# Softmax normalisation moved from the attention matrix to the output: reciprocals turned by TensorE, transposed copies shared between ScalarE and VectorE

A Trainium2 kernel in raw Bass, reviewed for correctness before it was run.

## The reference

~~~python
import numpy as np
import jax
import jax.numpy as jnp
def _softmax(x, axis=-1):
    return jax.nn.softmax(x, axis=axis)
def _gelu(x):
    return jax.nn.gelu(x, approximate=True)
def _silu(x):
    return jax.nn.silu(x)
def _sigmoid(x):
    return jax.nn.sigmoid(x)
def _layernorm(x, axis=-1, eps=1e-05):
    m = jnp.mean(x, axis=axis, keepdims=True)
    v = jnp.var(x, axis=axis, keepdims=True)
    return (x - m) / jnp.sqrt(v + eps)
def _scatter_add(tgt, idx, src, axis=0):
    return tgt.at[idx].add(src)
def _segment_sum(src, seg, n):
    return jax.ops.segment_sum(src, seg, n)
kernel_name = 'mk_conv_seq_d1_conv_nchw256_r4_248427'
def setup_inputs(seed: int=0):
    np.random.seed(seed)
    _w = jnp.asarray
    def _rec_inputs():
        import jax
        import jax.numpy as jnp
        _gk = jax.random.key(seed)
        x = 7.22e-05 + 1 * jax.random.normal(jax.random.fold_in(_gk, 1), (8, 64, 16, 16), jnp.float32)
        return x
    x = _rec_inputs()
    def _L0_conv_setup():
        import jax, jax.numpy as jnp
        import numpy as np
        EPS = 1e-05
        GROUPS = 32
        def group_norm(x, w, b):
            B, C, H, W = x.shape
            g = GROUPS
            xr = x.reshape(B, g, C // g, H * W)
            mean = xr.mean(axis=(2, 3), keepdims=True)
            var = xr.var(axis=(2, 3), keepdims=True)
            h = ((xr - mean) / jnp.sqrt(var + EPS)).reshape(B, C, H, W)
            return h * w[None, :, None, None] + b[None, :, None, None]
        key = jax.random.key(seed)
        ks = jax.random.split(key, 7)
        B, C, H, W = (8, 64, 16, 16)
        d = C // 8
        x = jax.random.normal(ks[0], (B, C, H, W), dtype=jnp.float32)
        norm_w = 1.0 + 0.1 * jax.random.normal(ks[1], (C,), dtype=jnp.float32)
        norm_b = 0.1 * jax.random.normal(ks[2], (C,), dtype=jnp.float32)
        s = 1.0 / np.sqrt(C)
        Wq = jax.random.normal(ks[3], (d, C), dtype=jnp.float32) * s
        Wk = jax.random.normal(ks[4], (d, C), dtype=jnp.float32) * s
        Wv = jax.random.normal(ks[5], (C, C), dtype=jnp.float32) * s
        Wproj = jax.random.normal(ks[6], (C, C), dtype=jnp.float32) * s
        gamma = jnp.full((1,), 0.5, dtype=jnp.float32)
        return {'x': x, 'norm_w': norm_w, 'norm_b': norm_b, 'Wq': Wq, 'Wk': Wk, 'Wv': Wv, 'Wproj': Wproj, 'gamma': gamma}
    _L0_conv_all = _L0_conv_setup()
    _L0_conv_in = {k: v for k, v in _L0_conv_all.items() if k in ('norm_w', 'norm_b', 'Wq', 'Wk', 'Wv', 'Wproj', 'gamma')}
    del _L0_conv_all
    return {'x': x, 'L0_conv_norm_w': _L0_conv_in['norm_w'], 'L0_conv_norm_b': _L0_conv_in['norm_b'], 'L0_conv_Wq': _L0_conv_in['Wq'], 'L0_conv_Wk': _L0_conv_in['Wk'], 'L0_conv_Wv': _L0_conv_in['Wv'], 'L0_conv_Wproj': _L0_conv_in['Wproj'], 'L0_conv_gamma': _L0_conv_in['gamma']}
def reference(x, L0_conv_norm_w, L0_conv_norm_b, L0_conv_Wq, L0_conv_Wk, L0_conv_Wv, L0_conv_Wproj, L0_conv_gamma):
    import jax
    import jax.numpy as jnp
    def _L0_conv_ref(x, norm_w, norm_b, Wq, Wk, Wv, Wproj, gamma):
        import jax, jax.numpy as jnp
        import numpy as np
        EPS = 1e-05
        GROUPS = 32
        def group_norm(x, w, b):
            B, C, H, W = x.shape
            g = GROUPS
            xr = x.reshape(B, g, C // g, H * W)
            mean = xr.mean(axis=(2, 3), keepdims=True)
            var = xr.var(axis=(2, 3), keepdims=True)
            h = ((xr - mean) / jnp.sqrt(var + EPS)).reshape(B, C, H, W)
            return h * w[None, :, None, None] + b[None, :, None, None]
        B, C, H, W = x.shape
        N = H * W
        h = group_norm(x, norm_w, norm_b)
        hf = h.reshape(B, C, N)
        d = Wq.shape[0]
        q = jnp.einsum('dc,bcn->bnd', Wq, hf)
        k = jnp.einsum('dc,bcn->bdn', Wk, hf)
        v = jnp.einsum('oc,bcn->bno', Wv, hf)
        scale = d ** (-0.5)
        attn = jax.nn.softmax(jnp.einsum('bnd,bdm->bnm', q, k) * scale, axis=-1)
        out = jnp.einsum('bnm,bmo->bno', attn, v)
        out = out.transpose(0, 2, 1).reshape(B, C, H, W)
        proj = jnp.einsum('oc,bchw->bohw', Wproj, out)
        return x + gamma[0] * proj
    def _gn(v, G=32, eps=1e-05):
        B_, C_, H_, W_ = v.shape
        g = v.reshape(B_, G, C_ // G, H_, W_)
        m = jnp.mean(g, axis=(2, 3, 4), keepdims=True)
        s = jnp.var(g, axis=(2, 3, 4), keepdims=True)
        return ((g - m) / jnp.sqrt(s + eps)).reshape(v.shape)
    def _ln_c(v, eps=1e-06):
        m = jnp.mean(v, axis=1, keepdims=True)
        s = jnp.var(v, axis=1, keepdims=True)
        return (v - m) / jnp.sqrt(s + eps)
    def _ln_t(v, eps=1e-05):
        m = jnp.mean(v, axis=-1, keepdims=True)
        s = jnp.var(v, axis=-1, keepdims=True)
        return (v - m) / jnp.sqrt(s + eps)
    def _to_tokens(v):
        B_, C_, H_, W_ = v.shape
        return v.reshape(B_, C_, H_ * W_).transpose(0, 2, 1)
    def _from_tokens(t, like):
        B_, C_, H_, W_ = like.shape
        return t.transpose(0, 2, 1).reshape(B_, C_, H_, W_)
    x = _L0_conv_ref(x, L0_conv_norm_w, L0_conv_norm_b, L0_conv_Wq, L0_conv_Wk, L0_conv_Wv, L0_conv_Wproj, L0_conv_gamma)
    return x
_drawn_inputs = setup_inputs
def setup_inputs(seed=0):
    import zlib
    import numpy as np
    out = dict(_drawn_inputs(seed))
    spreads = {}
    factors = {'L0_conv_norm_w': 2.878}
    for name, (base, spread) in spreads.items():
        noise = np.random.default_rng([zlib.crc32(name.encode()), seed]).standard_normal(out[name].shape)
        drawn = base * np.exp(spread * noise) if base else spread * noise
        out[name] = jnp.asarray(drawn.astype(out[name].dtype))
    for name, factor in factors.items():
        out[name] = (out[name] * factor).astype(out[name].dtype)
    return out
~~~

## The kernel before

This version passed the check below.

~~~python
from contextlib import ExitStack
import concourse.bass as bass
from concourse import mybir
ALU = mybir.AluOpType
ACT = mybir.ActivationFunctionType
AX_X = mybir.AxisListType.X
F32 = mybir.dt.float32
F32R = mybir.dt.float32r
BF16 = mybir.dt.bfloat16
B, C, HH, WW = 8, 64, 16, 16
N = HH * WW
GROUPS = 32
CPG = C // GROUPS
D = C // 8
EPS = 1e-5
SCALE = float(D) ** -0.5
P = 128
PAIRS = B // 2
QUADS = B // 4
PARTS = 4
ROWS = PARTS * D
NH = N // P
NORM_W, NORM_B, GAMMA, QMASK, KMASK = range(5)
WQ = KMASK + 1
WK = WQ + 2 * ROWS
WV = WK + 2 * ROWS
WPROJ = WV + P
PACK_COLS = WPROJ + P
WARM = (3968, 640, 1536, 512, 1024)
def build_attention(nc, x, pack, out):
    x_pairs = x.rearrange("(j s) c n -> j (s c) n", s=2)
    out_pairs = out.rearrange("(j s) c n -> j (s c) n", s=2)
    with ExitStack() as ctx:
        def sb(name, shape, dt=F32):
            return ctx.enter_context(nc.sbuf_tensor(name, shape, dt))
        def bank(name):
            return ctx.enter_context(nc.psum_tensor(name, [P, 512], F32))
        def sem(name):
            return ctx.enter_context(nc.semaphore(name))
        X = sb("X", [P, PAIRS, N])
        par = sb("par", [P, PACK_COLS])
        zeros = sb("zeros", [P, 512], BF16)
        neg_half_g = sb("neg_half_g", [P, P])
        ident = sb("ident", [P, P])
        exponent = sb("exponent", [P, 2])
        warm_exp = sb("warm_exp", [P, 1])
        stats = sb("stats", [P, PAIRS, 6])
        mv = sb("mv", [P, PAIRS, 2])
        dev = sb("dev", [P, PAIRS])
        dev2 = sb("dev2", [P, PAIRS])
        var = sb("var", [P, PAIRS])
        negm_w = sb("negm_w", [P, PAIRS])
        rstd = sb("rstd", [P, PAIRS])
        mul = sb("mul", [P, PAIRS])
        add = sb("add", [P, PAIRS])
        H = sb("H", [P, PAIRS, N])
        WU = sb("WU", [P, P])
        QKhi = sb("QKhi", [P, QUADS, 2 * N], F32R)
        Qs = sb("Qs", [P, QUADS, N], F32R)
        Ks = sb("Ks", [P, QUADS, N], F32R)
        WQS = sb("WQS", [P, 2 * ROWS])
        U = sb("U", [P, PAIRS, NH, P])
        negmax = sb("negmax", [P, B, NH])
        den = sb("den", [P, B, NH])
        rec = sb("rec", [P, B, NH])
        E = sb("E", [P, B, NH, N])
        A = sb("A", [P, B, NH, N])
        AT = sb("AT", [P, B, NH, N])
        Y = sb("Y", [P, PAIRS, N])
        bank_t = [bank("t0"), bank("t1")]
        bank_q, bank_k = bank_t
        bank_s = [bank(f"s{i}") for i in range(4)]
        bank_u = bank("bank_u")
        bank_o = bank("bank_o")
        bank_gn = [bank_s[3], bank_s[2]]
        bank_m = bank_o
        last = PAIRS - 1
        outputs = [(p, slice(0, N), (bank_o, bank_u)[p % 2]) for p in range(last)]
        outputs += [(last, slice(0, P), bank_u), (last, slice(P, N), bank_o)]
        x_in = [sem(f"x_in{j}") for j in range(PAIRS)]
        par_in = sem("par_in")
        zeros_set, neg_g_set, ident_set = sem("zeros_set"), sem("neg_g_set"), sem("ident_set")
        exponent_set, wq_scaled, pool_chain = sem("exponent_set"), sem("wq_scaled"), sem("pool_chain")
        stats_done, mv_done, group_stats = sem("stats_done"), sem("mv_done"), sem("group_stats")
        dev_done, dev2_done, var_done, negm_w_done = sem("dev_done"), sem("dev2_done"), sem("var_done"), sem("negm_w_done")
        rstd_done, mul_done, add_done = sem("rstd_done"), sem("mul_done"), sem("add_done")
        h_dve, h_act = sem("h_dve"), sem("h_act")
        wu_ready, wu_kept = sem("wu_ready"), sem("wu_kept")
        qk_ready, qk_high, qk_stacked = sem("qk_ready"), sem("qk_high"), sem("qk_stacked")
        u_ready, u_kept = sem("u_ready"), sem("u_kept")
        s_ready, max_done, exp_done = sem("s_ready"), sem("max_done"), sem("exp_done")
        rec_done, normed = sem("rec_done"), sem("normed")
        turned, at_even, at_odd = sem("turned"), sem("at_even"), sem("at_odd")
        pv_ready = sem("pv_ready")
        y_done, y_out = sem("y_done"), sem("y_out")
        block = ctx.enter_context(nc.Block())
        @block.sync
        def _(sp):
            for j in (0, 2):
                sp.dma_start(X[:, j, :], x_pairs[j]).then_inc(x_in[j], 16)
            for j in range(last):
                sp.wait_ge(y_done, j + 1)
                sp.dma_start(out_pairs[j], Y[:, j, :]).then_inc(y_out, 16)
            for h in range(NH):
                tokens = slice(h * P, (h + 1) * P)
                sp.wait_ge(y_done, PAIRS + h)
                sp.dma_start(out_pairs[last][:, tokens], Y[:, last, tokens]).then_inc(y_out, 16)
            sp.wait_ge(y_out, 16 * (last + NH))
        @block.gpsimd
        def _(pool):
            nc.gpsimd.memset(ident[:], 0.0).then_inc(pool_chain, 1)
            nc.gpsimd.memset(neg_half_g[:], -1.0 / CPG).then_inc(pool_chain, 1)
            pool.wait_ge(pool_chain, 1)
            nc.gpsimd.affine_select(out=ident[:], in_=ident[:], compare_op=ALU.not_equal, fill=1.0, base=0,
                                    pattern=[[-1, P]], channel_multiplier=1).then_inc(ident_set, 1)
            blocks = neg_half_g[:].rearrange("p (g c) -> p g c", c=CPG)
            pool.wait_ge(pool_chain, 2)
            nc.gpsimd.affine_select(out=blocks, in_=blocks, compare_op=ALU.is_ge, fill=0.0, base=0,
                                    pattern=[[-CPG, P // CPG], [0, CPG]], channel_multiplier=1).then_inc(pool_chain, 1)
            pool.wait_ge(pool_chain, 3)
            nc.gpsimd.affine_select(out=blocks, in_=blocks, compare_op=ALU.is_ge, fill=0.0, base=CPG - 1,
                                    pattern=[[CPG, P // CPG], [0, CPG]], channel_multiplier=-1).then_inc(neg_g_set, 1)
            nc.gpsimd.memset(exponent[:], -0.5).then_inc(exponent_set, 1)
            pool.wait_ge(par_in, 16)
            nc.gpsimd.tensor_scalar(WQS[:], par[:, WQ:WQ + 2 * ROWS], SCALE, None, ALU.mult).then_inc(wq_scaled, 1)
            pool.wait_ge(exponent_set, 1)
            for q in range(QUADS):
                two = slice(2 * q, 2 * q + 2)
                pool.wait_ge(var_done, q + 1)
                nc.gpsimd.tensor_tensor(rstd[:, two], var[:, two], exponent[:], ALU.pow).then_inc(rstd_done, 1)
        @block.scalar
        def _(act):
            for j in (1, 3):
                act.dma_start(X[:, j, :], x_pairs[j]).then_inc(x_in[j], 16)
            act.dma_start(par[:], pack).then_inc(par_in, 16)
            act.wait_ge(zeros_set, 1)
            nc.scalar.activation(warm_exp[:], zeros[:, 0:1], ACT.Exp)
            def keep_high(q, t):
                act.wait_ge(qk_ready, 2 * q + t + 1)
                nc.scalar.copy(QKhi[:, q, t * N:(t + 1) * N], (bank_q, bank_k)[t][:, 0:N]).then_inc(qk_high, 1)
            def norm_odd(q):
                j = 2 * q + 1
                act.wait_ge(mul_done, q + 1)
                act.wait_ge(add_done, 2 * q + 1)
                act.wait_ge(x_in[j], 16)
                nc.scalar.activation(H[:, j, :], X[:, j, :], ACT.Identity, bias=add[:, j:j + 1],
                                     scale=mul[:, j:j + 1]).then_inc(h_act, 1)
            def keep_u(q):
                act.wait_ge(u_ready, q + 1)
                nc.scalar.copy(U[:, 2 * q:2 * q + 2, :, :].rearrange("p j h c -> p (j h c)"), bank_u[:]).then_inc(u_kept, 1)
            def exps(b):
                act.wait_ge(max_done, b + 1)
                for h in range(NH):
                    nc.scalar.activation(E[:, b, h, :], bank_s[b % 4][:, h * N:(h + 1) * N], ACT.Exp,
                                         bias=negmax[:, b, h:h + 1], accum_out=den[:, b, h:h + 1]).then_inc(exp_done, 1)
            def keep_turned(b):
                act.wait_ge(turned, b + 1)
                nc.scalar.copy(AT[:, b, :, :].rearrange("p m n -> p (m n)"),
                               bank_t[b % 2][:]).then_inc((at_even, at_odd)[b % 2], 1)
            def keep_wu():
                act.wait_ge(wu_ready, 1)
                nc.scalar.activation(WU[:], bank_m[:, 0:P], ACT.Copy,
                                     scale=par[:, GAMMA:GAMMA + 1]).then_inc(wu_kept, 1)
            norm_odd(0)
            keep_wu()
            norm_odd(1)
            keep_high(0, 0)
            keep_high(0, 1)
            keep_u(0)
            keep_high(1, 0)
            exps(0)
            keep_high(1, 1)
            exps(1)
            keep_u(1)
            for b in range(2, B):
                exps(b)
                keep_turned(b - 2)
            keep_turned(B - 2)
        @block.vector
        def _(dve):
            nc.vector.memset(zeros[:], 0.0).then_inc(zeros_set, 1)
            def channel_stats(q):
                for j in (2 * q, 2 * q + 1):
                    dve.wait_ge(x_in[j], 16)
                    nc.vector.bn_stats(stats[:, j, :], X[:, j, :]).then_inc(stats_done, 1)
                for j in (2 * q, 2 * q + 1):
                    dve.wait_ge(stats_done, j + 1)
                    nc.vector.bn_aggr(mv[:, j, :], stats[:, j, :]).then_inc(mv_done, 1)
            def group_var(q):
                two = slice(2 * q, 2 * q + 2)
                dve.wait_ge(group_stats, q + 1)
                neg = bank_gn[q][:, 0:4].rearrange("p (j t) -> p t j", t=2)
                nc.vector.tensor_tensor(dev[:, two], neg[:, 0, :], mv[:, two, 0], ALU.add).then_inc(dev_done, 1)
                dve.wait_ge(dev_done, q + 1)
                nc.vector.tensor_tensor(dev2[:, two], dev[:, two], dev[:, two], ALU.mult).then_inc(dev2_done, 1)
                dve.wait_ge(dev2_done, q + 1)
                nc.vector.scalar_tensor_tensor(out=var[:, two], in0=dev2[:, two], scalar=EPS, in1=neg[:, 1, :],
                                               op0=ALU.add, op1=ALU.subtract).then_inc(var_done, 1)
                if q == 0:
                    dve.wait_ge(par_in, 16)
                nc.vector.tensor_scalar(negm_w[:, two], neg[:, 0, :], par[:, NORM_W:NORM_W + 1], None,
                                        ALU.mult).then_inc(negm_w_done, 1)
            def affine(q):
                j = 2 * q
                dve.wait_ge(rstd_done, q + 1)
                nc.vector.tensor_scalar(mul[:, j:j + 2], rstd[:, j:j + 2], par[:, NORM_W:NORM_W + 1], None,
                                        ALU.mult).then_inc(mul_done, 1)
                dve.wait_ge(negm_w_done, q + 1)
                for i in (1, 0):
                    nc.vector.tensor_scalar(add[:, j + i:j + i + 1], negm_w[:, j + i:j + i + 1],
                                            rstd[:, j + i:j + i + 1], par[:, NORM_B:NORM_B + 1], ALU.mult,
                                            ALU.add).then_inc(add_done, 1)
                dve.wait_ge(mul_done, q + 1)
                dve.wait_ge(add_done, 2 * q + 2)
                nc.vector.tensor_scalar(H[:, j, :], X[:, j, :], mul[:, j:j + 1], add[:, j:j + 1], ALU.mult,
                                        ALU.add).then_inc(h_dve, 1)
            def stack(q):
                for t, (dst, src, mask) in enumerate(((Qs, bank_q, QMASK), (Ks, bank_k, KMASK))):
                    dve.wait_ge(qk_high, 2 * q + t + 1)
                    nc.vector.scalar_tensor_tensor(out=dst[:, q, :], in0=QKhi[:, q, t * N:(t + 1) * N].bitcast(F32),
                                                   scalar=par[:, mask:mask + 1], in1=src[:, 0:N],
                                                   op0=ALU.mult, op1=ALU.add).then_inc(qk_stacked, 1)
            def row_max(b):
                dve.wait_ge(s_ready, b + 1)
                nc.vector.tensor_reduce(negmax[:, b, :], bank_s[b % 4][:].rearrange("p (h m) -> p h m", h=NH),
                                        AX_X, ALU.max, negate=True).then_inc(max_done, 1)
            def reciprocal(b):
                dve.wait_ge(exp_done, NH * (b + 1))
                nc.vector.reciprocal(rec[:, b, :], den[:, b, :]).then_inc(rec_done, 1)
            def normalize(b):
                dve.wait_ge(rec_done, b + 1)
                for h in range(NH):
                    nc.vector.tensor_scalar(A[:, b, h, :], E[:, b, h, :], rec[:, b, h:h + 1], None,
                                            ALU.mult).then_inc(normed, 1)
            def keep_turned(b):
                dve.wait_ge(turned, b + 1)
                nc.vector.tensor_copy(AT[:, b, :, :].rearrange("p m n -> p (m n)"), bank_t[b % 2][:]).then_inc(at_odd, 1)
            def residual(n):
                p, tokens, bank = outputs[n]
                dve.wait_ge(pv_ready, n + 1)
                nc.vector.tensor_tensor(Y[:, p, tokens], bank[:, tokens], X[:, p, tokens],
                                        ALU.add).then_inc(y_done, 1)
            channel_stats(0)
            channel_stats(1)
            group_var(0)
            group_var(1)
            affine(0)
            affine(1)
            stack(0)
            row_max(0)
            row_max(1)
            stack(1)
            for b in range(B):
                reciprocal(b)
                if b + 2 < B:
                    row_max(b + 2)
                normalize(b)
                if b % 2 == 1 and b >= 5:
                    residual(b // 2 - 2)
            residual(last - 1)
            keep_turned(B - 1)
            for h in range(NH):
                residual(last + h)
        @block.tensor
        def _(pe):
            pe.wait_ge(zeros_set, 1)
            def keep_warm(stage, bank):
                left = WARM[stage]
                while left > 0:
                    n = min(left, 512)
                    nc.tensor.matmul(bank[:, 0:n], zeros[:, 0:P], zeros[:, 0:n], start=True, stop=True)
                    left -= n
            def weights_u():
                pe.wait_ge(par_in, 16)
                nc.tensor.matmul(bank_m[:, 0:P], par[:, WV:WV + P], par[:, WPROJ:WPROJ + P], start=True,
                                 stop=True).then_inc(wu_ready, 1)
            def group_stats_of(q):
                if q == 0:
                    pe.wait_ge(neg_g_set, 1)
                pe.wait_ge(mv_done, 2 * q + 2)
                nc.tensor.matmul(bank_gn[q][:, 0:4], neg_half_g[:],
                                 mv[:, 2 * q:2 * q + 2, :].rearrange("p j t -> p (j t)"), start=True,
                                 stop=True).then_inc(group_stats, 1)
            def project_qk(q):
                if q == 0:
                    pe.wait_ge(wq_scaled, 1)
                pe.wait_ge(h_dve, q + 1)
                pe.wait_ge(h_act, q + 1)
                if q >= 1:
                    pe.wait_ge(qk_stacked, 2 * q)
                for dst, w in ((bank_q, WQS[:]), (bank_k, par[:, WK:WK + 2 * ROWS])):
                    for i, j in enumerate((2 * q, 2 * q + 1)):
                        mm = nc.tensor.matmul(dst[2 * ROWS * i:2 * ROWS * (i + 1), 0:N], w, H[:, j, :], start=True, stop=True)
                    mm.then_inc(qk_ready, 1)
            def project_u(q):
                if q == 0:
                    pe.wait_ge(wu_kept, 1)
                else:
                    pe.wait_ge(u_kept, q)
                for i, j in enumerate((2 * q, 2 * q + 1)):
                    for h in range(NH):
                        k = (i * NH + h) * P
                        mm = nc.tensor.matmul(bank_u[:, k:k + P], H[:, j, h * P:(h + 1) * P], WU[:], start=True,
                                              stop=True)
                mm.then_inc(u_ready, 1)
            def scores_by_query(p):
                if p % 2 == 0:
                    pe.wait_ge(qk_stacked, p + 2)
                for b in (2 * p, 2 * p + 1):
                    if p >= 2:
                        pe.wait_ge(exp_done, NH * (b - 3))
                    r = ROWS * (b % 4)
                    for h in range(NH):
                        mm = nc.tensor.matmul(bank_s[b % 4][:, h * N:(h + 1) * N],
                                              Qs[r:r + ROWS, b // 4, h * P:(h + 1) * P], Ks[r:r + ROWS, b // 4, :],
                                              start=True, stop=True)
                    mm.then_inc(s_ready, 1)
            def turn_attention(b):
                if b == 0:
                    pe.wait_ge(ident_set, 1)
                    pe.wait_ge(qk_stacked, 2 * QUADS)
                if b >= 2:
                    pe.wait_ge((at_even, at_odd)[b % 2], b // 2)
                for h in range(NH):
                    pe.wait_ge(normed, NH * b + h + 1)
                    for m in range(NH):
                        mm = nc.tensor.transpose(bank_t[b % 2][:, m * N + h * P:m * N + (h + 1) * P],
                                                 A[:, b, h, m * P:(m + 1) * P], ident[:])
                mm.then_inc(turned, 1)
            def weigh_values(n):
                p, tokens, bank = outputs[n]
                pe.wait_ge(at_even, p + 1)
                pe.wait_ge(at_odd, p + 1)
                if p % 2 == 0:
                    pe.wait_ge(u_kept, p // 2 + 1)
                if n == 0:
                    pe.wait_ge(wu_kept, 1)
                if n == 1:
                    pe.wait_ge(u_kept, QUADS)
                if n >= 2:
                    pe.wait_ge(y_done, n - 1)
                for m in range(NH):
                    for i in range(2):
                        mm = nc.tensor.matmul(bank[i * C:(i + 1) * C, tokens], U[:, p, m, i * C:(i + 1) * C],
                                              AT[:, 2 * p + i, m, tokens], start=(m == 0), stop=(m == NH - 1))
                mm.then_inc(pv_ready, 1)
            keep_warm(0, bank_s[0])
            group_stats_of(0)
            keep_warm(1, bank_s[0])
            group_stats_of(1)
            keep_warm(2, bank_s[0])
            weights_u()
            project_qk(0)
            project_u(0)
            keep_warm(3, bank_s[0])
            scores_by_query(0)
            project_qk(1)
            project_u(1)
            scores_by_query(1)
            for p in range(PAIRS):
                if p + 2 < PAIRS:
                    scores_by_query(p + 2)
                turn_attention(2 * p)
                if p >= 1:
                    weigh_values(p - 1)
                turn_attention(2 * p + 1)
            for h in range(NH):
                weigh_values(last + h)
def pack_parameters(norm_w, norm_b, Wq, Wk, Wv, Wproj, gamma, np):
    pack = np.zeros((P, PACK_COLS), np.float32)
    part = (np.arange(P) % ROWS) // D
    pack[:, QMASK] = np.where(part >= 2, -1.0, 0.0)
    pack[:, KMASK] = np.where(part % 2 == 1, -1.0, 0.0)
    for s in range(2):
        rows = slice(s * C, (s + 1) * C)
        pack[rows, NORM_W], pack[rows, NORM_B] = norm_w, norm_b
        for part in range(PARTS):
            k = s * ROWS + part * D
            pack[rows, WQ + k:WQ + k + D] = Wq.T
            pack[rows, WK + k:WK + k + D] = Wk.T
        pack[rows, WV + s * C:WV + (s + 1) * C] = Wv
        pack[rows, WPROJ + s * C:WPROJ + (s + 1) * C] = Wproj.T
    pack[:, GAMMA] = gamma[0]
    return pack
def kernel(x, L0_conv_norm_w, L0_conv_norm_b, L0_conv_Wq, L0_conv_Wk, L0_conv_Wv, L0_conv_Wproj, L0_conv_gamma):
    import numpy as np
    import concourse.bacc as bacc
    from concourse.bass_utils import run_bass_kernel_spmd
    x = np.ascontiguousarray(x).reshape(B, C, N)
    pack = pack_parameters(*(np.asarray(v) for v in (L0_conv_norm_w, L0_conv_norm_b, L0_conv_Wq, L0_conv_Wk,
                                                      L0_conv_Wv, L0_conv_Wproj, L0_conv_gamma)), np)
    nc = bacc.Bacc("TRN2", target_bir_lowering=False, num_devices=1)
    arrays = {"x_dram": x, "pack_dram": pack}
    args = [nc.dram_tensor(name, v.shape, F32, kind="ExternalInput").ap() for name, v in arrays.items()]
    out = nc.dram_tensor("out_dram", (B, C, N), F32, kind="ExternalOutput").ap()
    build_attention(nc, *args, out)
    got = run_bass_kernel_spmd(nc, [arrays], core_ids=[0])
    return got.results[0]["out_dram"].reshape(B, C, HH, WW)
~~~

## The change

The change stops normalising the 256×256 attention matrix on VectorE. TensorE transposes the raw exponentials, weighs the values with them, and the result is multiplied afterwards by the reciprocal row sums. Those reciprocals are laid along the free axis by a matmul of a broadcast `rec` column against `ident`, into the unused upper half of the output bank, and ScalarE copies them to `share`. The change relieves VectorE of two wide multiplies per batch, and VectorE now makes three of the eight PSUM copies, listed in `COPIED_BY_DVE`.

~~~diff
--- before.py
+++ after.py
@@ -26,8 +26,9 @@
 WV = WK + 2 * ROWS
 WPROJ = WV + P
 PACK_COLS = WPROJ + P
 WARM = (3968, 640, 1536, 512, 1024)
+COPIED_BY_DVE = (2, 5, 7)
 def build_attention(nc, x, pack, out):
     x_pairs = x.rearrange("(j s) c n -> j (s c) n", s=2)
     out_pairs = out.rearrange("(j s) c n -> j (s c) n", s=2)
     with ExitStack() as ctx:
@@ -63,10 +64,11 @@
         negmax = sb("negmax", [P, B, NH])
         den = sb("den", [P, B, NH])
         rec = sb("rec", [P, B, NH])
         E = sb("E", [P, B, NH, N])
-        A = sb("A", [P, B, NH, N])
-        AT = sb("AT", [P, B, NH, N])
+        ET = sb("ET", [P, B, NH, N])
+        share = sb("share", [P, PAIRS, N])
+        O = sb("O", [P, PAIRS, N])
         Y = sb("Y", [P, PAIRS, N])
         bank_t = [bank("t0"), bank("t1")]
         bank_q, bank_k = bank_t
         bank_s = [bank(f"s{i}") for i in range(4)]
@@ -88,10 +90,10 @@
         wu_ready, wu_kept = sem("wu_ready"), sem("wu_kept")
         qk_ready, qk_high, qk_stacked = sem("qk_ready"), sem("qk_high"), sem("qk_stacked")
         u_ready, u_kept = sem("u_ready"), sem("u_kept")
         s_ready, max_done, exp_done = sem("s_ready"), sem("max_done"), sem("exp_done")
-        rec_done, normed = sem("rec_done"), sem("normed")
-        turned, at_even, at_odd = sem("turned"), sem("at_even"), sem("at_odd")
+        rec_done, rec_turned, share_kept, scaled = sem("rec_done"), sem("rec_turned"), sem("share_kept"), sem("scaled")
+        turned, et_even, et_odd = sem("turned"), sem("et_even"), sem("et_odd")
         pv_ready = sem("pv_ready")
         y_done, y_out = sem("y_done"), sem("y_out")
         block = ctx.enter_context(nc.Block())
         @block.sync
@@ -154,10 +156,13 @@
                     nc.scalar.activation(E[:, b, h, :], bank_s[b % 4][:, h * N:(h + 1) * N], ACT.Exp,
                                          bias=negmax[:, b, h:h + 1], accum_out=den[:, b, h:h + 1]).then_inc(exp_done, 1)
             def keep_turned(b):
                 act.wait_ge(turned, b + 1)
-                nc.scalar.copy(AT[:, b, :, :].rearrange("p m n -> p (m n)"),
-                               bank_t[b % 2][:]).then_inc((at_even, at_odd)[b % 2], 1)
+                nc.scalar.copy(ET[:, b, :, :].rearrange("p m n -> p (m n)"),
+                               bank_t[b % 2][:]).then_inc((et_even, et_odd)[b % 2], 1)
+            def keep_share(p):
+                act.wait_ge(rec_turned, p + 1)
+                nc.scalar.copy(share[:, p, :], outputs[p][2][:, N:2 * N]).then_inc(share_kept, 1)
             def keep_wu():
                 act.wait_ge(wu_ready, 1)
                 nc.scalar.activation(WU[:], bank_m[:, 0:P], ACT.Copy,
                                      scale=par[:, GAMMA:GAMMA + 1]).then_inc(wu_kept, 1)
@@ -171,12 +176,15 @@
             exps(0)
             keep_high(1, 1)
             exps(1)
             keep_u(1)
-            for b in range(2, B):
-                exps(b)
-                keep_turned(b - 2)
-            keep_turned(B - 2)
+            for b in range(B):
+                if b >= 1 and b + 1 < B:
+                    exps(b + 1)
+                if b % 2 == 1:
+                    keep_share(b // 2)
+                if b not in COPIED_BY_DVE:
+                    keep_turned(b)
         @block.vector
         def _(dve):
             nc.vector.memset(zeros[:], 0.0).then_inc(zeros_set, 1)
             def channel_stats(q):
@@ -226,21 +234,20 @@
                                         AX_X, ALU.max, negate=True).then_inc(max_done, 1)
             def reciprocal(b):
                 dve.wait_ge(exp_done, NH * (b + 1))
                 nc.vector.reciprocal(rec[:, b, :], den[:, b, :]).then_inc(rec_done, 1)
-            def normalize(b):
-                dve.wait_ge(rec_done, b + 1)
-                for h in range(NH):
-                    nc.vector.tensor_scalar(A[:, b, h, :], E[:, b, h, :], rec[:, b, h:h + 1], None,
-                                            ALU.mult).then_inc(normed, 1)
             def keep_turned(b):
                 dve.wait_ge(turned, b + 1)
-                nc.vector.tensor_copy(AT[:, b, :, :].rearrange("p m n -> p (m n)"), bank_t[b % 2][:]).then_inc(at_odd, 1)
+                nc.vector.tensor_copy(ET[:, b, :, :].rearrange("p m n -> p (m n)"), bank_t[b % 2][:]).then_inc((et_even, et_odd)[b % 2], 1)
+            def scale_output(n):
+                p, tokens, bank = outputs[n]
+                dve.wait_ge(pv_ready, n + 1)
+                dve.wait_ge(share_kept, p + 1)
+                nc.vector.tensor_tensor(O[:, p, tokens], bank[:, tokens], share[:, p, tokens], ALU.mult).then_inc(scaled, 1)
             def residual(n):
                 p, tokens, bank = outputs[n]
-                dve.wait_ge(pv_ready, n + 1)
-                nc.vector.tensor_tensor(Y[:, p, tokens], bank[:, tokens], X[:, p, tokens],
-                                        ALU.add).then_inc(y_done, 1)
+                dve.wait_ge(scaled, n + 1)
+                nc.vector.tensor_tensor(Y[:, p, tokens], O[:, p, tokens], X[:, p, tokens], ALU.add).then_inc(y_done, 1)
             channel_stats(0)
             channel_stats(1)
             group_var(0)
             group_var(1)
@@ -250,16 +257,20 @@
             row_max(0)
             row_max(1)
             stack(1)
             for b in range(B):
-                reciprocal(b)
                 if b + 2 < B:
                     row_max(b + 2)
-                normalize(b)
-                if b % 2 == 1 and b >= 5:
+                reciprocal(b)
+                if b in COPIED_BY_DVE:
+                    keep_turned(b)
+                if b % 2 == 1 and b >= 3:
+                    scale_output(b // 2 - 1)
+                if b % 2 == 0 and b >= 4:
                     residual(b // 2 - 2)
             residual(last - 1)
-            keep_turned(B - 1)
+            for h in range(NH):
+                scale_output(last + h)
             for h in range(NH):
                 residual(last + h)
         @block.tensor
         def _(pe):
@@ -319,32 +330,43 @@
                 if b == 0:
                     pe.wait_ge(ident_set, 1)
                     pe.wait_ge(qk_stacked, 2 * QUADS)
                 if b >= 2:
-                    pe.wait_ge((at_even, at_odd)[b % 2], b // 2)
+                    pe.wait_ge((et_even, et_odd)[b % 2], b // 2)
                 for h in range(NH):
-                    pe.wait_ge(normed, NH * b + h + 1)
+                    pe.wait_ge(exp_done, NH * b + h + 1)
                     for m in range(NH):
                         mm = nc.tensor.transpose(bank_t[b % 2][:, m * N + h * P:m * N + (h + 1) * P],
-                                                 A[:, b, h, m * P:(m + 1) * P], ident[:])
+                                                 E[:, b, h, m * P:(m + 1) * P], ident[:])
                 mm.then_inc(turned, 1)
             def weigh_values(n):
                 p, tokens, bank = outputs[n]
-                pe.wait_ge(at_even, p + 1)
-                pe.wait_ge(at_odd, p + 1)
+                pe.wait_ge(et_even, p + 1)
+                pe.wait_ge(et_odd, p + 1)
                 if p % 2 == 0:
                     pe.wait_ge(u_kept, p // 2 + 1)
-                if n == 0:
-                    pe.wait_ge(wu_kept, 1)
-                if n == 1:
-                    pe.wait_ge(u_kept, QUADS)
-                if n >= 2:
-                    pe.wait_ge(y_done, n - 1)
+                pe.wait_ge(share_kept, p + 1)
+                if n == last + 1:
+                    pe.wait_ge(scaled, last)
                 for m in range(NH):
                     for i in range(2):
                         mm = nc.tensor.matmul(bank[i * C:(i + 1) * C, tokens], U[:, p, m, i * C:(i + 1) * C],
-                                              AT[:, 2 * p + i, m, tokens], start=(m == 0), stop=(m == NH - 1))
+                                              ET[:, 2 * p + i, m, tokens], start=(m == 0), stop=(m == NH - 1))
                 mm.then_inc(pv_ready, 1)
+            def turn_reciprocals(p):
+                pe.wait_ge(rec_done, 2 * p + 2)
+                if p == 0:
+                    pe.wait_ge(wu_kept, 1)
+                if p == 1:
+                    pe.wait_ge(u_kept, QUADS)
+                if p >= 2:
+                    pe.wait_ge(scaled, p - 1)
+                for h in range(NH):
+                    for i in range(2):
+                        mm = nc.tensor.matmul(outputs[p][2][i * C:(i + 1) * C, N + h * P:N + (h + 1) * P],
+                                              rec[:, 2 * p + i, h:h + 1].to_broadcast([P, C]), ident[:], start=True,
+                                              stop=True)
+                mm.then_inc(rec_turned, 1)
             keep_warm(0, bank_s[0])
             group_stats_of(0)
             keep_warm(1, bank_s[0])
             group_stats_of(1)
@@ -356,15 +378,17 @@
             scores_by_query(0)
             project_qk(1)
             project_u(1)
             scores_by_query(1)
+            turn_attention(0)
             for p in range(PAIRS):
+                turn_attention(2 * p + 1)
                 if p + 2 < PAIRS:
                     scores_by_query(p + 2)
-                turn_attention(2 * p)
-                if p >= 1:
-                    weigh_values(p - 1)
-                turn_attention(2 * p + 1)
+                turn_reciprocals(p)
+                if p < last:
+                    turn_attention(2 * p + 2)
+                    weigh_values(p)
             for h in range(NH):
                 weigh_values(last + h)
 def pack_parameters(norm_w, norm_b, Wq, Wk, Wv, Wproj, gamma, np):
     pack = np.zeros((P, PACK_COLS), np.float32)
~~~

## The check

The check is the build for the chip, then a run in the instruction-level simulator with its race detector on. The run must end, and the outputs must be finite and agree with the reference within bounds. The ways it can end:

A. it passes
B. a data race: two accesses to the same memory (SBUF, PSUM or DRAM) that nothing orders, a PSUM bank conflict among them
C. a semaphore race: a wait that different increments can meet, or an increment or clear that is not ordered with a wait and can change what the wait sees
D. deadlock or hang: instructions wait on each other for ever, whether the build finds the cycle, the simulator stops, or the run times out
E. NaN or inf turns up in an output or on the way
F. wrong values: finite, but they differ from the reference by more than the check allows
G. a read of memory that was never written or still holds another tile's data, or an access out of bounds
H. the build refuses the kernel: no space, an operand or instruction that the hardware rules do not allow, or a check of the builder such as low-precision accumulation
I. the chip stops the program with an error

## The review, before the run

**Algebra and layout.** The transposes give `ET[key, b, m, query]`, and `weigh_values` sums U·ET over both key halves. In `turn_reciprocals` the stationary operand is `rec[:, 2p+i, h]` repeated over 64 columns, so `out[c, n] = rec[n]`. It lands at partitions `i*C` and columns `N + h*P`, matching channel block i and token h·128+n. Gamma is already in WU. E is at most 1 and den at least 1, so dividing later is safe in fp32.

**bank_o, in order.**
- `weights_u` writes and `keep_wu` reads. `turn_reciprocals(0)` waits `wu_kept`.
- `keep_share(0)` reads columns 256:512. `weigh_values(0)` writes 0:256 only after `share_kept >= 1`, so there is no collision within the bank.
- `scale_output(0)` reads after `pv_ready >= 1`. `turn_reciprocals(2)` waits `scaled >= 1`.
- `weigh_values(2)` waits `share_kept >= 3`. `weigh_values(4)` waits `scaled >= 3`, after `scale_output(2)`.

**bank_u, in order.**
- `turn_reciprocals(1)` waits `u_kept >= 2`, and `weigh_values(1)` waits `share_kept >= 2`.
- `turn_reciprocals(3)` waits `scaled >= 2`, and `weigh_values(3)` waits `share_kept >= 4`.
- The last two outputs lie in different banks, so `scale_output(3)` may overlap `weigh_values(4)`.

**bank_t.** `turn_attention(0)` waits `qk_stacked >= 4`, which clears the bank_q and bank_k readers. From b=2 it waits the even or odd counter at b//2, which is the copy of b−2.

**bank_s.** `exp_done >= NH*(b-3)` still covers `exps(b-4)`, which itself waits for the row maximum.

**Semaphores with two incrementing engines.** `et_even` is raised by ACT(0), DVE(2), ACT(4), ACT(6). `et_odd` is raised by ACT(1), ACT(3), DVE(5), DVE(7). Each copy waits `turned >= b+1`, and `turn_attention(b)` has waited for the copy of b−2. Successive increments are therefore ordered through TensorE, and no wait can be met by the wrong one. The earlier `at_odd` mixed engines in the same way. `rec_turned`, `share_kept`, `scaled` and `pv_ready` each have one producer, in order.

**Deadlock, the tight places.**
- DVE b=2: `keep_turned(2)` needs `turned >= 3`. PE must pass `turn_reciprocals(0)`, which needs `rec_done >= 2`, already given at b=1. It also needs `exps(2)`, whose `row_max(2)` ran at b=0.
- DVE b=3: `scale_output(0)` needs `weigh_values(0)`, hence `keep_share(0)` and `keep_turned(1)`. ACT runs both straight after `exps(2)`.
- DVE b=5: `reciprocal(5)` needs `exps(5)`, which follows `keep_share(1)` on ACT. That needs `rec_done >= 4`, given at b=3.
- PE `turn_reciprocals(2)` needs `rec_done >= 6` and `scaled >= 1`. Both precede DVE's wait in `scale_output(1)`.
- Tail: `turn_reciprocals(3)` needs `rec_done >= 8` and `scaled >= 2`. `weigh_values(3)` needs `keep_turned(6)` and `keep_turned(7)`, neither of which waits for it. `weigh_values(4)` needs `scaled >= 3`, which DVE reaches before waiting for `pv_ready >= 4`.

No cycle remains.

**SBUF.** `O` is read after `scaled >= n+1`, and `share` after `share_kept >= p+1`. `rec` has its own column per batch and is read by PE after `rec_done`. Output DMAs wait `y_done` 1 to 5, and `residual` runs in that order. Net space falls: A (16 KiB per partition) goes, and share and O (4 KiB each) come.

**Written-bits.** The accumulations for i=0 and i=1 use different quadrants, as before. In `turn_reciprocals` the h=1 start clears the bits of h=0 but not its data, and nothing accumulates there. The score matmuls already rely on this. The Trainium skill's page "PSUM — Partial Sum Buffer" states that only the bits are cleared.

**Operands.** `scale_output` has one PSUM input. `residual` has two SBUF inputs at partition 0.

**Least trusted.** The zero-step stationary operand `rec[:, 2 * p + i, h:h + 1].to_broadcast([P, C])` is new to this kernel. Dim 0 steps one row, the repeat is in the free dimension, and the shapes 128×64 and 128×128 match the 64×128 output. The builder refusing it is the main residual risk.

A 0.88, B 0.03, C 0.02, D 0.02, E 0.005, F 0.015, G 0.01, H 0.015, I 0.005

Forecast: A

## The result

The version passed the check.

## An earlier try

An earlier version of this change deadlocked:

~~~text
DeadlockException: Deadlock detected!
simulate(): machine quiescent with 18 timeline(s) still parked — deadlock:
  core 0 I-176: parked on SemWait { wait: SyncWait { sync_type: semaphore, id: 113, ant_name: Some("group_stats"), wait_mode: sem_ge_imm, wait_value: Some(1), wait_reg: None }, receive_overhead_ns: 7 }
  core 0 I-178: parked on DeviceAcquire { device: Engine { engine: DVE, component: WAIT_STAGE }, role: OTHER, parts: DeviceParts { mask: 65535, mode: 0 } }
  core 0 I-180: parked on DeviceAcquire { device: Engine { engine: DVE, component: WAIT_STAGE }, role: OTHER, parts: DeviceParts { mask: 65535, mode: 0 } }
  core 0 I-182: parked on DeviceAcquire { device: Engine { engine: DVE, component: WAIT_STAGE }, role: OTHER, parts: DeviceParts { mask: 65535, mode: 0 } }
  core 0 I-184: parked on DeviceAcquire { device: Engine { engine: DVE, component: WAIT_STAGE }, role: OTHER, parts: DeviceParts { mask: 65535, mode: 0 } }
  core 0 I-186: parked on DeviceAcquire { device: Engine { engine: DVE, component: WAIT_STAGE }, role: OTHER, parts: DeviceParts { mask: 65535, mode: 0 } }
[cut]
~~~

From that version to this one:

~~~diff
--- before.py
+++ after.py
@@ -366,6 +366,19 @@
                                               rec[:, 2 * p + i, h:h + 1].to_broadcast([P, C]), ident[:], start=True,
                                               stop=True)
                 mm.then_inc(rec_turned, 1)
+            keep_warm(0, bank_s[0])
+            group_stats_of(0)
+            keep_warm(1, bank_s[0])
+            group_stats_of(1)
+            keep_warm(2, bank_s[0])
+            weights_u()
+            project_qk(0)
+            project_u(0)
+            keep_warm(3, bank_s[0])
+            scores_by_query(0)
+            project_qk(1)
+            project_u(1)
+            scores_by_query(1)
             turn_attention(0)
             for p in range(PAIRS):
                 turn_attention(2 * p + 1)
~~~

## Why

**The opening of the TensorE stream, which the earlier try decides.** On VectorE, `group_var(0)` comes right after the two `channel_stats` calls and waits `dve.wait_ge(group_stats, q + 1)`, that is, for 1. The log shows a wait on `group_stats` with `wait_value: Some(1)`, with later VectorE instructions parked behind it in `WAIT_STAGE`.

Only `group_stats_of` raises that semaphore. The earlier version defined it on TensorE but, as the repair diff shows, lacked the thirteen opening calls. The first call left was `turn_attention(0)`, which waits `qk_stacked` for 4. On VectorE, `stack(0)` and `stack(1)` raise that, and both stand after `group_var(0)`. VectorE therefore waited for an increment that no instruction would give, and TensorE's first call needed work queued behind that wait. The log is cut before any TensorE line, so TensorE's side is read from the code. With the calls restored, the run ends.

**Two uses of one output bank.** Reciprocals go to columns 256:512 of `bank_o` or `bank_u`, weighted values to 0:256.
- `weigh_values` waits `pe.wait_ge(share_kept, p + 1)`, so ScalarE has finished reading before TensorE writes the same bank. Without that wait nothing would order the two for pairs 2 and 3, whose odd copies VectorE makes, and disjoint columns would not help: the Trainium skill's page "PSUM — Partial Sum Buffer" counts a collision per bank and quadrant (not run).
- On the bank's next turn, `pe.wait_ge(scaled, p - 1)` holds `turn_reciprocals(2)` until `scale_output(0)` has read `bank_o`, and `turn_reciprocals(3)` until `scale_output(1)` has read `bank_u`.
- A value of `p + 1` there would hang: `turn_reciprocals(2)` would wait for `scale_output(2)`, which needs `weigh_values(2)`, later in TensorE's own order (not run).
- The last output returns to `bank_o` under `pe.wait_ge(scaled, last)`, with `last` equal to 3.

**The accumulation bits.** A `start=True` matmul clears the bits of its bank in the quadrants it writes. In TensorE order all four reciprocal matmuls of a pair precede its `weigh_values`, so none falls between the `m == 0` and `m == NH - 1` matmuls of that group. The two `i` halves lie in different quadrants. On the chip, one reciprocal matmul placed inside the group, in the same bank and quadrants, would make the second half overwrite the first (not run).

**Counters raised by two engines.** `et_even` is raised for batches 0, 2, 4, 6 by ScalarE, VectorE, ScalarE, ScalarE. `et_odd` is raised for 1, 3, 5, 7 by ScalarE, ScalarE, VectorE, VectorE. From batch 2 on, `turn_attention(b)` waits for `b // 2`, which includes the copy of b−2, and the copy of b waits `turned` at `b + 1`. Successive increments are thus chained through TensorE. The passing run had the race detector on.

**The numbers.** `turn_reciprocals` multiplies a column of `rec`, repeated 64 times, with `ident`. This gives `rec[n]` on each of 64 partitions, in the layout of the weighted values. The row maximum is subtracted, so `E` is at most about 1 and `den` at least about 1. Dividing after the sum neither overflows nor divides by zero.

**Not settled.** No run leaves out a single wait, so the need for each of them is read from the code. The margin to the reference is not shown.

## On a chip

The pass does not show whether the new split of copies between ScalarE and VectorE is faster, nor how the zero-step stationary operand from `to_broadcast([P, C])` behaves on silicon; nothing shown covers either. Several semaphores are raised only by the last matmul of a group, as in `mm.then_inc(rec_turned, 1)`; that matmuls complete in program order on the chip rests on the Trainium skill's page "TensorE: Matmul & The Clock Gate".

## The review in hindsight

The forecast was right. What decided it was following each output bank through its two roles, above all "`weigh_values(0)` writes 0:256 only after `share_kept >= 1`" and "`turn_reciprocals(2)` waits `scaled >= 1`", together with the trip-by-trip search for a cycle. The builder's acceptance of the broadcast operand, named as least trusted, is settled by the pass.

There is one omission, harmless here because the opening calls are unchanged from the kernel before, which passed. The search for a hang starts at "DVE b=2" and takes the opening of the TensorE stream for granted. The review never matches `group_stats` or the first `qk_stacked` waits with a call that raises them. The earlier try failed exactly there. In this version the calls are present, so the verdict stands, but the step that would have caught the earlier fault was not written down.

## What to carry to other kernels

When one engine's instruction stream is rearranged, match every wait on the other engines with a call that is really issued, not merely a helper that is defined; the earlier try hung because the opening calls were missing. When a PSUM bank takes a second purpose in unused columns, order every access by bank and quadrant, since accesses by two engines at the same time can collide even in disjoint columns. When two engines raise one counter and a wait for part of its count could be met by the wrong increment, find the chain that fixes the order of their increments.
